# A change to a kernel

A Trainium2 kernel in Tile. Each change is traced through the code before it is run; then its result is given, and at the end why.

## The inputs

From the reference program:

~~~python
kernel_name = 'mk_gnn_preln_d2_gnn_r8_d3d61d'
~~~

The reference program's inputs, by name, type and shape:

~~~text
x: float32 [1250, 1024]
src: int32 [20000]
dst: int32 [20000]
edge_weight: float32 [20000]
L0_gnn_wenc: float32 [500, 1024]
L0_gnn_benc: float32 [500]
L0_gnn_wdec: float32 [1024, 500]
L0_gnn_bdec: float32 [1024]
L0_gnn_conv_weight: float32 [500, 500]
L0_gnn_lin_weight: float32 [500, 500]
L1_gnn_W: float32 [1024, 1024]
L1_gnn_b: float32 [1024]
~~~

## The kernel

This version passes the check below. Parts that the changes do not touch are left out, as marked.

~~~python
from contextlib import ExitStack
import concourse.bass as bass
import concourse.tile as tile
from concourse import mybir
from concourse.masks import make_identity
from concourse._compat import with_exitstack
F32 = mybir.dt.float32
FR = mybir.dt.float32r
F16 = mybir.dt.float16
BF16 = mybir.dt.bfloat16
I32 = mybir.dt.int32
AF = mybir.ActivationFunctionType
OP = mybir.AluOpType
AX = mybir.AxisListType
P = 128
EPS = 1e-5
MAGIC = 1.5 * 2.0**23
N_BIG = 18
N_MID = 14
WARM = 18
ORDER = {
    (0, -1): "stats 0, stats 1 0, stats 1 1, highv 0, low 0, lowp 1, norm 0 0, highv 1, norm 0 1, "
             "lowp 3, norm 1 0, norm 1 1, half 0 0, half 1 0, lowp 2, stats 2 0, stats 2 1, half 0 1, "
             "high 2, half 1 1, lowp 4",
    (0, 0): "stats 3 0, stats 3 1, lowp 5, stats 4, norm 2, high 3",
    (0, 3): "half 2 0, norm 3",
    (0, 4): "half 2 1",
    (0, 5): "low 7, lowp 6, stats 5, half 3 1, half 3 0",
    (0, 6): "norm 4",
    (0, 9): "stats 6",
    (1, 0): "norm 5",
    (1, 2): "half 5 0, stats 7, half 4 1",
    (1, 3): "starts 0",
    (1, 4): "norm 6, half 4 0, norm 7, load 8",
    (1, 6): "half 5 1, load 9",
    (1, 7): "stats 8, starts 1",
    (2, 0): "half 6 1, stats 9",
    (2, 4): "lin, starts 2, norm 8, half 6 0",
    (2, 5): "half 7 0, norm 9",
    (2, 6): "rows, half 7 1",
    (3, 0): "half 8 1",
    (3, 1): "half 8 0",
    (3, 3): "half 9 0, gather, half 9 1",
    (3, 4): "fields",
    (3, 6): "keys",
    (4, 1): "splitlin, columns",
    (4, 4): "work",
    (4, 5): "work",
    (4, 6): "work, count",
    (4, 7): "conv",
}
@with_exitstack
def kernel_body(
    ctx: ExitStack,
    tc: tile.TileContext,
    x: bass.AP,
    src: bass.AP,
    dst: bass.AP,
    edge_weight: bass.AP,
    wencT: bass.AP,
    benc: bass.AP,
    wdecT: bass.AP,
    bdec: bass.AP,
    conv: bass.AP,
    linT: bass.AP,
    w1T: bass.AP,
    b1: bass.AP,
    out: bass.AP,
):
    nc = tc.nc
    N, D = x.shape
    E = src.shape[0]
    EMB = conv.shape[0]
    T = 125
    NT = N // T
    KD = D // P
    EC = EMB // T
    CH = 2 * T
    NCH = N // CH
    HALF = D // 2
    GS = 5
    NG = N // GS
    NB = NG // T
    GRAN = 8
    WIN = P
    NW = (E - WIN) // GRAN + 1
    NS = E // GRAN
    PB = 5
    APARTS = ((0, 4), (4, 4), (8, 2))
    const = ctx.enter_context(tc.tile_pool(name="const", bufs=1))
    mem = ctx.enter_context(tc.tile_pool(name="mem", bufs=1))
    small = ctx.enter_context(tc.tile_pool(name="small", bufs=4))
    dram = ctx.enter_context(tc.tile_pool(name="dram", bufs=1, space=bass.MemoryType.DRAM))
    ps_acc = ctx.enter_context(tc.tile_pool(name="ps_acc", bufs=4, space=bass.MemoryType.PSUM))
    ps_t = ctx.enter_context(tc.tile_pool(name="ps_t", bufs=2, space=bass.MemoryType.PSUM))
    ps_oh = ctx.enter_context(tc.tile_pool(name="ps_oh", bufs=2, space=bass.MemoryType.PSUM))
    class Slots:
        def __init__(self, tag, n):
            self.tag = tag
            self.free = list(range(n))
            self.of = {}
        def tile(self, shape, dtype, name):
            i = self.free.pop(0)
            t = mem.tile(shape, dtype, tag=f"{self.tag}{i}", name=name)
            self.of[name] = i
            return t
        def give(self, *names):
            for name in names:
                self.free.append(self.of.pop(name))
    big = Slots("big", N_BIG)
    mid = Slots("mid", N_MID)
    win = dram.tile([NW, 3, WIN], F32, name="win")
    x1_d = dram.tile([NT, P, D], F32, name="x1_d")
    c_d = dram.tile([NT, P, N], BF16, name="c_d")
    dinv_d = dram.tile([N], F32, name="dinv_d")
    def move(dst_, src_):
        n = dst_.shape[0]
        m = n - n % 16
        nc.sync.dma_start(dst_[:m], src_[:m])
        if m < n:
            nc.sync.dma_start(dst_[m:], src_[m:])
    wenc = []
    wenc_v = wencT.rearrange("(k p) e -> p k e", p=P)
    xs = {}
    def rows(a, t):
        return a[: min(P, N - t * T)]
    def load_x(t):
        xs[t] = mid.tile([P, D], F32, f"x{t}")
        pieces = 2 if t < 2 else 1
        for i in range(pieces):
            cs = slice(i * D // pieces, (i + 1) * D // pieces)
            move(rows(xs[t], t)[:, cs], rows(x[t * T :, :], t)[:, cs])
    in_order = ExitStack()
    in_order.enter_context(tc.manual_schedule())
    load_x(0)
    load_x(1)
    wencf = [mid.tile([P, 2, EMB], F32, f"wencf{j}") for j in range(KD // 2)]
    for j, f in enumerate(wencf):
        nc.sync.dma_start(f, wenc_v[:, 2 * j : 2 * j + 2, :])
        if j > 0:
            load_x(j + 1)
    benc_sb = const.tile([T, EC], F32, name="benc_sb")
    nc.sync.dma_start(benc_sb, benc)
    dsb = const.tile([T, NS // T, GRAN], I32, name="dsb")
    for t in range(5, 8):
        load_x(t)
    for i, a in enumerate((src, dst, edge_weight)):
        v = bass.AP(a.tensor, a.offset, [[GRAN, NW], [1, WIN]])
        if a.dtype != F32:
            v = v.bitcast(F32)
        move(win[:, i, :], v)
    nc.sync.dma_start(dsb, dst.rearrange("(p j g) -> p j g", p=T, g=GRAN))
    half_neg = const.tile([P, NT], F32, name="half_neg")
    nc.vector.memset(half_neg, -0.5)
    table = const.tile([P, 1], F32, name="table")
    nc.scalar.activation(table, half_neg[:, 0:1], AF.Sigmoid)
    idle = const.tile([P, 512], BF16, name="idle")
    nc.vector.memset(idle, 0.0)
    warm = ps_oh.tile([P, 512], F32, tag="poh", name="warm")
    for _ in range(WARM):
        nc.tensor.matmul(warm, idle[:, :P], idle, start=True, stop=True)
    ident = const.tile([P, P], F32, name="ident")
    make_identity(nc, ident)
    ident_b = const.tile([P, P], BF16, name="ident_b")
    nc.vector.tensor_copy(ident_b, ident)
    ones_b = const.tile([P, 1], BF16, name="ones_b")
    nc.vector.memset(ones_b, 1.0)
    ones_f = const.tile([P, 1], F32, name="ones_f")
    nc.vector.memset(ones_f, 1.0)
    ints = mid.tile([P, 512], I32, "ints")
    nc.gpsimd.iota(ints[:, :NG], pattern=[[GS, NG]], base=0, channel_multiplier=0)
    thr = const.tile([P, NG], F16, name="thr")
    nc.vector.tensor_copy(thr, ints[:, :NG])
    nc.gpsimd.iota(ints[:, NG : NG + P], pattern=[[1, P]], base=0, channel_multiplier=0)
    cols = const.tile([P, P], BF16, name="cols")
    nc.vector.tensor_copy(cols, ints[:, NG : NG + P])
    nc.gpsimd.iota(
        ints[:T, NG + P : NG + P + NB], pattern=[[GS * T, NB]], base=0, channel_multiplier=GS
    )
    base_f = const.tile([T, NB], F32, name="base_f")
    nc.vector.tensor_copy(base_f, ints[:T, NG + P : NG + P + NB])
    mid.give("ints")
    def stats(xt, mv):
        st = small.tile([T, 2, 6], F32, name="st")
        for i in range(2):
            nc.vector.bn_stats(st[:, i, :], xt[:T, i * HALF : (i + 1) * HALF])
        nc.vector.bn_aggr(mv, st)
    def root(mv, rs):
        ve = small.tile([T, 1], F32, name="ve")
        nc.vector.tensor_scalar_add(ve, mv[:, 1:2], EPS)
        nc.gpsimd.tensor_tensor(rs[:, 0:1], ve, half_neg[:T, 0:1], op=OP.pow)
    def shift(mv, rs):
        nc.vector.scalar_tensor_tensor(
            rs[:, 1:2], mv[:, 0:1], -1.0, rs[:, 0:1], op0=OP.mult, op1=OP.mult
        )
    def relu(to, xt, rs):
        nc.scalar.activation(to, xt, AF.Relu, bias=rs[:, 1:2], scale=rs[:, 0:1])
    def half_transposed(t, q, pool=ps_t, tag="pt"):
        hi, lo = hn[t // 2]
        at = slice(t % 2 * T, (t % 2 + 1) * T)
        p = pool.tile([P, 512], F32, tag=tag, name="pt")[:, : 4 * T].rearrange("p (k n) -> p k n", k=4)
        for k in range(4):
            kk = 4 * q + k
            nc.tensor.transpose(p[:, k, :], xs[t][:T, kk * P : (kk + 1) * P], ident[:T, :T])
        ks = slice(4 * q, 4 * q + 4)
        nc.scalar.copy(hi[:, ks, at], p)
        nc.vector.tensor_sub(lo[:, ks, at], p, hi[:, ks, at])
    hn = {}
    def begin_chunk(c):
        hn[c] = tuple(big.tile([P, KD, CH], FR, f"hn{s}{c}") for s in "hl")
    norms = {}
    def row_stats(t, *halves):
        if t not in norms:
            norms[t] = [small.tile([T, n], F32, name=s) for s, n in (("st", 12), ("mv", 2), ("rs", 2))]
        st, mv, rs = norms[t]
        st = st.rearrange("p (i s) -> p i s", i=2)
        for i in halves or range(2):
            nc.vector.bn_stats(st[:, i, :], xs[t][:T, i * HALF : (i + 1) * HALF])
        if 0 not in halves:
            nc.vector.bn_aggr(mv, st)
            ve = small.tile([T, 2], F32, name="ve")
            nc.gpsimd.tensor_scalar(ve[:, 0:1], mv[:, 1:2], EPS, None, op0=OP.add)
            nc.gpsimd.tensor_scalar(ve[:, 1:2], mv[:, 0:1], -1.0, None, op0=OP.mult)
            nc.gpsimd.tensor_tensor(rs[:, 0:1], ve[:, 0:1], half_neg[:T, 0:1], op=OP.pow)
            nc.gpsimd.tensor_tensor(rs[:, 1:2], ve[:, 1:2], rs[:, 0:1], op=OP.mult)
    def normed(t, *halves):
        for i in halves or (slice(0, D),):
            at = i if not halves else slice(i * HALF, (i + 1) * HALF)
            relu(xs[t][:T, at], xs[t][:T, at], norms[t][2])
    wenc.extend(big.tile([P, 2, 2, EMB], FR, f"wenc{j}") for j in range(KD // 2))
    def high_wenc(j, copy=nc.scalar.copy):
        copy(wenc[j][:, 0], wencf[j])
    lows = []
    def low_wenc(k, low=nc.vector):
        j, i = divmod(k, 2)
        low.tensor_sub(wenc[j][:, 1, i], wencf[j][:, i], wenc[j][:, 0, i])
        lows.append(j)
        if lows.count(j) == 2:
            mid.give(f"wencf{j}")
    def pairs(ap):
        names = "abcdef"[: len(ap.shape) - 1]
        return ap.rearrange(f"{' '.join(names)} (y z) -> {' '.join(names)} y z", z=2)
    PARTS = ((0, 0), (0, 1), (1, 0))
    def product(p, terms, between=None):
        for part, (i, j) in enumerate(PARTS):
            for n, (left, right) in enumerate(terms):
                nc.tensor.matmul(
                    p, left[i], right[j],
                    start=(part == 0 and n == 0), stop=(part == 2 and n == len(terms) - 1),
                )
            if part == 1 and between:
                between()
    edges = {}
    def edge_starts(h):
        nj = NS // T // 2
        both = edges.setdefault("both", [])
        if h == 0:
            edges["smp"] = const.tile([T, NS // T, 2], F16, name="smp")
            nc.vector.tensor_copy(edges["smp"], dsb[:, :, 0:1].to_broadcast([T, NS // T, 2]))
        smp = edges["smp"]
        if h < 2:
            c = big.tile([T, nj, NG], BF16, f"cmp{h}")
            nc.vector.tensor_tensor(
                pairs(c), pairs(thr[:T]).unsqueeze(1).to_broadcast([T, nj, NG // 2, 2]),
                smp[:, h * nj : (h + 1) * nj].unsqueeze(2).to_broadcast([T, nj, NG // 2, 2]),
                op=OP.is_gt,
            )
            both.append(c)
        else:
            c, half = both[0], nj // 2
            nc.vector.tensor_add(c, c, both[1])
            nc.vector.tensor_add(c[:, :half], c[:, :half], c[:, half:])
            edges["below"] = c
    def edge_rows():
        c = edges["below"]
        half = c.shape[1] // 2
        ps = ps_t.tile([P, 512], F32, tag="pt", name="pstart")
        for b in range(NB):
            for j in range(half):
# ... lines 280 to 282 left out
                )
        big.give("cmp0", "cmp1")
        sf = const.tile([T, NB], F32, name="sf")
        row = const.tile([T, NB], I32, name="row")
# ... lines 287 to 289 left out
    def edge_gather():
        row = edges["row"]
        ed = big.tile([T, NB, 3, WIN], F32, "ed")
        for b in range(NB):
            nc.gpsimd.indirect_dma_start(
                out=ed[:, b].rearrange("p f e -> p (f e)"), out_offset=None,
                in_=win.rearrange("r f e -> r (f e)"),
                in_offset=bass.IndirectOffsetOnAxis(ap=row[:, b : b + 1], axis=0),
            )
        edges["ed"] = ed
    def edge_fields():
        ed = edges["ed"]
        wk = edges["wk"] = big.tile([T, 7, NB, WIN], F32, "wk")
        sf, df, dd, m, a, key, r = (wk[:, i] for i in range(7))
        f5 = edges["f5"] = mid.tile([T, NB, 5, WIN], BF16, "f5")
        hit = edges["hits"] = const.tile([T, 1], F32, name="hit")
# ... lines 306 to 324 left out
    def edge_keys():
        wk, f5 = edges["wk"], edges["f5"]
        sf, df, dd, m, a, key, r = (wk[:, i] for i in range(7))
        nc.vector.scalar_tensor_tensor(f5[:, :, 0, :], a, -float(T), sf, op0=OP.mult, op1=OP.add)
        nc.vector.scalar_tensor_tensor(key, a, float(GS), dd, op0=OP.mult, op1=OP.add)
        nc.vector.scalar_tensor_tensor(key, key, 1.0, m, op0=OP.add, op1=OP.mult)
        nc.vector.tensor_scalar(f5[:, :, 1, :], key, -1.0, None, op0=OP.add)
        big.give("ed", "wk")
    def edge_columns():
        f5 = edges["f5"]
        eb = const.tile([P, NG, 2], BF16, name="eb")
        ed4 = mid.tile([P, NG * 8], BF16, "ed4")
        ek = ed4[:, : NG * 2].rearrange("p (g z) -> p g z", z=2)
        ew = ed4[:, NG * 2 :].rearrange("p (g q z) -> p g q z", q=3, z=2)
        for b in range(NB):
            p = ps_t.tile([P, 5, T + 1], BF16, tag="pt", name=f"pe{b}")
# ... lines 341 to 351 left out
    def edge_count():
        hp = ps_t.tile([P, 4, T], F32, tag="pt", name="hp")
        nc.tensor.matmul(hp[:1, 0, 0:1], edges["hits"], ones_f[:T], start=True, stop=True)
        hit_i = const.tile([1, 1], I32, name="hit_i")
        nc.vector.tensor_copy(hit_i, hp[:1, 0, 0:1])
        edges["hit"] = hit_i
    A = {}
    C = {}
    degp = const.tile([T, NT, NT], F32, name="degp")
    M = GS * NT
    STEPS = CH // (PB * GS)
    built = []
    def one_hots(n):
        gs = slice(n * PB, (n + 1) * PB)
        eb, ek, ew = edges["eb"], edges["ek"], edges["ew"]
        t = mid.tile([P, PB * (P + 4 * M)], BF16, f"oh{n}")
# ... lines 368 to 383 left out
    def adjacency():
        n, bo, mv = built.pop(0)
        c, i = divmod(n, STEPS)
        if i == 0:
            A[c] = [big.tile([T, 2, m, CH], FR, f"A{c}_{q}") for q, (_, m) in enumerate(APARTS)]
        p = ps_oh.tile([P, 512], F32, tag="poh", name="poh")[:, : PB * 2 * M].rearrange(
# ... lines 390 to 411 left out
        if k == 0:
            C[j] = mid.tile([P, NT, T], BF16, f"cnt{j}")
# ... lines 414 to 426 left out
    def edge_work(n):
        owed[0] += n
        while owed[0] >= 1 - 1e-6 and (todo or built):
            owed[0] -= 1
            if todo:
                one_hots(todo.pop(0))
            if len(built) > 2 or not todo:
                adjacency()
    hT = {}
    def encoded(c, ec, p):
        hf = mid.tile([T, CH], F32, f"hf{c}_{ec}")
        nc.scalar.activation(
            hf, p[:T, :CH], AF.Sigmoid, bias=benc_sb[:, ec : ec + 1], scale=1.0
        )
        nc.scalar.copy(hT[c][:, 0, ec, :], hf)
        nc.vector.tensor_sub(hT[c][:, 1, ec, :], hf, hT[c][:, 0, ec, :])
        mid.give(f"hf{c}_{ec}")
    def encode(c, between):
        hi, lo = hn[c]
        hT[c] = big.tile([T, 2, EC, CH], FR, f"hT{c}")
        def left(k, ec, s):
            return wenc[k // 2][:, s, k % 2, ec * T : (ec + 1) * T]
        if c == 0:
            ps = [ps_acc.tile([P, 512], F32, tag="acc", name="penc") for _ in range(EC)]
            def multiply(ec, k, which=range(3)):
                for n in which:
                    i, j = PARTS[n]
                    nc.tensor.matmul(
                        ps[ec][:T, :CH], left(k, ec, i), hn[c][j][:, k, :],
                        start=(k == 0 and n == 0), stop=(k == KD - 1 and n == 2),
                    )
# ... lines 458 to 471 left out
        else:
            for ec in range(EC):
                p = ps_acc.tile([P, 512], F32, tag="acc", name="penc")
# ... lines 475 to 480 left out
                between(2 * ec + 1)
        big.give(f"hnh{c}", f"hnl{c}")
    staged = {}
    def load(n, view, name, extra=None):
        f = mid.tile([P, 1024], F32, f"{name}f")
        size = 1
        for w in view.shape[1:]:
            size *= w
        fv = f[:n, :size]
        if len(view.shape) == 3:
            fv = fv.rearrange("p (a b) -> p a b", a=view.shape[1])
        move(fv, view)
        if extra is not None:
            nc.sync.dma_start(f[n : n + 1, :size], extra.rearrange("(a b) -> a b", a=1))
            n += 1
        staged[name] = (f[:n, :size], n, size)
    def split(name, low):
        f, n, size = staged.pop(name)
        w = big.tile([n, 2, size], FR, name)
        nc.scalar.copy(w[:, 0], f)
        low.tensor_sub(w[:, 1], f, w[:, 0])
        mid.give(f"{name}f")
        return w
    def load_square(ap, name):
        v = ap.rearrange("(k p) e -> p k e", p=T)
        for j in range(2):
            load(T, v[:, 2 * j : 2 * j + 2, :], f"{name}{j}")
    def split_square(name):
        ws = [split(f"{name}{j}", nc.gpsimd) for j in range(2)]
        return lambda k, s: ws[k // 2][:, s, (k % 2) * EMB : (k % 2 + 1) * EMB]
    hl = {}
    h2 = {}
    def linear(c, lin, between):
        hl[c] = mid.tile([T, EC, CH], F32, f"hl{c}")
        for ec in range(EC):
            es = slice(ec * T, (ec + 1) * T)
            p = ps_acc.tile([P, 512], F32, tag="acc", name="plin")
# ... lines 518 to 526 left out
    def convolve(c, cv, between):
        h2[c] = big.tile([T, 2, 2, EMB], FR, f"h2_{c}")
        for i in range(2):
            p = ps_acc.tile([P, 512], F32, tag="acc", name="pconv")
# ... lines 531 to 540 left out
            between()
        big.give(f"hT{c}")
    aggT = {}
    def aggregate(c, between):
        agg = aggT[c] = big.tile([T + 1, 2, EC, CH], FR, f"agg{c}")
        nc.gpsimd.memset(agg[96:, 0, 0, :].bitcast(F32), 1.0)
        nc.gpsimd.memset(agg[96:, 1, 0, :].bitcast(F32), 0.0)
        for ec in range(EC):
            es = slice(ec * T, (ec + 1) * T)
            p = ps_acc.tile([P, 512], F32, tag="acc", name="pagg")
# ... lines 551 to 565 left out
            between()
        big.give(*(f"A{c}_{i}" for i in range(len(APARTS))))
        mid.give(f"hl{c}")
    parts = {}
    halves = []
    def half(t, q):
        half_transposed(t, q, *((ps_oh, "poh") if t == 1 else (ps_t, "pt")))
        halves.append(t)
        if halves.count(t) == 2:
            mid.give(f"x{t}")
    def split_lin():
        parts["lin"] = split_square("lin")
# ... lines 578 to 586 left out
    def between(slot):
        for step in ORDER.get(slot, "").split(", "):
            if step:
                name, *args = step.split()
                what[name](*map(int, args))
# ... lines 592 to 599 left out
    lin = parts["lin"]
    big.give(*(f"wenc{j}" for j in range(KD // 2)))
    for c in range(NCH):
        linear(c, lin, lambda: edge_work(0.8))
        if c == 1:
            cv = split_square("conv")
    big.give("lin0", "lin1")
    for c in range(NCH):
        convolve(c, cv, lambda: edge_work(1))
    big.give("conv0", "conv1")
    wdec_v = wdecT.rearrange("(k p) e -> p k e", p=T)
    wdec = []
    for c in range(NCH):
# ... lines 613 to 620 left out
        elif c == 3:
            wdec.extend(split(f"wdec{k}", nc.gpsimd) for k in range(EC))
            load_x(1)
    big.give(*(f"h2_{c}" for c in range(NCH)))
    mid.give("ed4")
    dinv = const.tile([T, NT], F32, name="dinv")
    deg = const.tile([T, NT], F32, name="deg")
    nc.vector.tensor_reduce(deg, degp, AX.X, OP.add)
    nc.gpsimd.tensor_tensor(dinv, deg, half_neg[:T], op=OP.pow)
    nc.sync.dma_start(dinv_d.rearrange("(t p) -> p t", p=T), dinv)
    CPARTS = ((0, 4), (4, 4), (8, 2))
    ct, cr = {}, {}
    sc = const.tile([T, NT], F32, name="sc")
    def load_counts(c):
        for t in (2 * c, 2 * c + 1):
            cr[t] = mid.tile([P, N], BF16, f"cr{t}")
            move(cr[t], c_d[t])
    def begin_counts(c):
        ct[c] = [mid.tile([T, m, CH], FR, f"ct{c}_{q}") for q, (_, m) in enumerate(CPARTS)]
    def counts(c, n):
        i, q = divmod(n, 3)
        t = 2 * c + i
        k0, m = CPARTS[q]
        p = ps_t.tile([P, 4, 2 * T], BF16, tag="pt", name="pct")
        for k in range(m):
            nc.tensor.transpose(
                p[:T, k, :T], cr[t][:T, (k0 + k) * T : (k0 + k + 1) * T], ident_b[:T, :T]
            )
        nc.scalar.copy(ct[c][q][:, :, i * T : (i + 1) * T], p[:T, :m, :T])
    def bias_factor(t):
        sp = small.tile([T, 2], F32, name="sp")
        for q in range(2):
            junk = mid.tile([T, N // 2], F32, f"junk{t}_{q}")
# ... lines 654 to 663 left out
    rs2 = const.tile([T, NT, 2], F32, name="rs2")
    y, yf, w1 = {}, {}, []
    w1_v = w1T.rearrange("(k p) e -> p k e", p=P)
    b1_sb = mid.tile([T, D], F32, "b1")
    dinv_b = [mid.tile([T, N // 2], F32, f"dinv_b{q}") for q in range(2)]
    def low_of_y(t):
        nc.vector.tensor_sub(y[t][:, 1], yf[t], y[t][:, 0])
        mid.give(f"yf{t}")
    for t in range(NT):
# ... lines 673 to 675 left out
        for half in range(2):
            cs = slice(half * HALF, (half + 1) * HALF)
            p = ps_acc.tile([P, 512], F32, tag="acc", name="pdec")
# ... lines 679 to 689 left out
            if 5 <= t < 8:
                counts(0, 2 * (t - 5) + half)
        if t + 2 < NT:
            load_x(t + 2)
        mv = small.tile([T, 2], F32, name="mv")
        rs = rs2[:, t, :]
        stats(xt, mv)
        root(mv, rs)
        move(rows(x1_d[t], t), rows(xs[t], t))
        if 0 < t < NT - 1:
            low_of_y(t - 1)
        shift(mv, rs)
        nc.vector.tensor_scalar(rs, rs, dinv[:, t : t + 1], None, op0=OP.mult)
        if t == NT - 1:
            low_of_y(t - 1)
        yf[t] = mid.tile([T, D], F32, f"yf{t}")
        y[t] = big.tile([T, 2, D], FR, f"y{t}")
        relu(yf[t], xt, rs)
        nc.scalar.copy(y[t][:, 0], yf[t])
        mid.give(f"x{t}")
        if i == 1:
            big.give(f"agg{c}")
        if t == 2:
            nc.sync.dma_start(b1_sb, b1.partition_broadcast(T))
            for q in range(2):
                nc.sync.dma_start(
                    dinv_b[q],
                    dinv_d[q * (N // 2) : (q + 1) * (N // 2)].partition_broadcast(T),
                )
        elif t == 3:
            load_counts(0)
            begin_counts(0)
        if 4 <= t < 7:
            load(P, w1_v[:, t - 4, :], f"w1_{t - 4}")
        if 6 <= t < 9:
            w1.append(split(f"w1_{t - 6}", nc.gpsimd))
    low_of_y(NT - 1)
    big.give(*(f"wdec{k}" for k in range(EC)))
    for k in range(len(w1), 6):
        load(P, w1_v[:, k, :], f"w1_{k}")
        w1.append(split(f"w1_{k}", nc.vector if k < 5 else nc.gpsimd))
    z = {}
    def gathered(c):
        z[c] = [mid.tile([P, 2, 2, CH], FR, f"z{c}_{q}") for q in range(KD // 2)]
        ps = {}
        def multiply(ms, ks):
            for k in ks:
                for m in ms:
                    for s in range(2):
                        nc.tensor.matmul(
                            ps[m][:, :CH], y[k][:, s, m * P : (m + 1) * P],
                            ct[c][k // 4][:, k % 4, :],
                            start=(k == 0 and s == 0), stop=(k == NT - 1 and s == 1),
                        )
        def begin(m, pool=ps_acc, tag="acc"):
            ps[m] = pool.tile([P, 512], F32, tag=tag, name="pz")
        def end(m):
            p, zt = ps.pop(m), z[c][m // 2]
            nc.scalar.copy(zt[:, 0, m % 2, :], p[:, :CH])
            nc.vector.tensor_sub(zt[:, 1, m % 2, :], p[:, :CH], zt[:, 0, m % 2, :])
        first = 6 if c == 0 else 0
        if first:
            for m in range(first):
                begin(m, *((ps_oh, "poh") if m < 2 else (ps_acc, "acc")))
            multiply(range(4), range(4))
            multiply(range(4, first), range(4))
            multiply(range(first), range(4, NT - 2))
            for m in (*range(2, first), 0, 1):
                multiply([m], range(NT - 2, NT))
                end(m)
        for m in range(first, KD):
            begin(m)
            multiply([m], range(NT))
            end(m)
        mid.give(*(f"ct{c}_{q}" for q in range(len(CPARTS))))
    def finish(c):
        x1 = {}
        for t in (2 * c, 2 * c + 1):
            r = mid.tile([P, D], F32, f"res{t}")
            move(rows(r, t), rows(x1_d[t], t))
            x1[t] = r[:T]
            nc.vector.scalar_tensor_tensor(
                x1[t], b1_sb, sc[:, t : t + 1], x1[t], op0=OP.mult, op1=OP.add
            )
        units = [(2 * c + i, slice(h * HALF, (h + 1) * HALF)) for i in range(2) for h in range(2)]
        if c == NCH - 1:
            t, cs = units.pop()
            middle = cs.start + HALF // 2
            units += [(t, slice(cs.start, middle)), (t, slice(middle, cs.stop))]
        ps = [
            (ps_acc if n < 4 else ps_oh).tile([P, 512], F32, tag="acc" if n < 4 else "poh", name="pout")
            for n in range(len(units))
        ]
        def multiply(u, m):
            t, cs = units[u]
            for n, (i, j) in enumerate(PARTS):
                nc.tensor.matmul(
                    ps[u][:T, : cs.stop - cs.start], z[c][m // 2][:, i, m % 2, (t % 2) * T : (t % 2 + 1) * T],
                    w1[m][:, j, cs],
                    start=(m == 0 and n == 0), stop=(m == KD - 1 and n == 2),
                )
        more = c + 1 < NCH
        if more:
            begin_counts(c + 1)
        for m in range(KD // 2):
            for u in range(len(units)):
                multiply(u, m)
            if more:
                counts(c + 1, m)
        for u, (t, cs) in enumerate(units):
            for m in range(KD // 2, KD):
                multiply(u, m)
            if more and u < 2:
                counts(c + 1, 4 + u)
            nc.vector.scalar_tensor_tensor(
                x1[t][:, cs], ps[u][:T, : cs.stop - cs.start], dinv[:, t : t + 1], x1[t][:, cs],
                op0=OP.mult, op1=OP.add,
            )
            move(out[t * T : (t + 1) * T, cs], x1[t][:, cs])
        mid.give(*(f"res{2 * c + i}" for i in range(2)), *(f"z{c}_{q}" for q in range(KD // 2)))
    for c in range(NCH):
        if c + 1 < NCH:
            load_counts(c + 1)
        gathered(c)
        if c == 0:
            for k in range(6, KD):
                load(P, w1_v[:, k, :], f"w1_{k}")
                w1.append(split(f"w1_{k}", nc.vector))
            bias_factor(0)
            bias_factor(1)
        finish(c)
        if c + 1 < NCH:
            bias_factor(2 * c + 2)
            bias_factor(2 * c + 3)
    return nc.values_load(edges["hit"], min_val=0, max_val=E)
TABLES = 2
BLK = 8
EARLIER = 1024.0
@with_exitstack
def tile_any_edges(
    ctx: ExitStack,
    tc: tile.TileContext,
    x: bass.AP,
    src: bass.AP,
    dst: bass.AP,
    edge_weight: bass.AP,
    wencT: bass.AP,
    benc: bass.AP,
    wdecT: bass.AP,
    bdec: bass.AP,
    conv: bass.AP,
    linT: bass.AP,
    w1T: bass.AP,
    b1: bass.AP,
    out: bass.AP,
):
    nc = tc.nc
    N, D = x.shape
    E = src.shape[0]
    EMB = conv.shape[0]
    NN = N * N
    NT = -(-N // P)
    KD = D // P
    EC = 4
    EP = EMB // EC
    HALF = D // 2
    NC = -(-E // P)
    node_tiles = [(t * P, min(P, N - t * P)) for t in range(NT)]
    node_chunks = [(t, node_tiles[t : t + 4]) for t in range(0, NT, 4)]
    const = ctx.enter_context(tc.tile_pool(name="const", bufs=1))
    small = ctx.enter_context(tc.tile_pool(name="small", bufs=3))
    dram = ctx.enter_context(tc.tile_pool(name="dram", bufs=1, space=bass.MemoryType.DRAM))
    ps_acc = ctx.enter_context(tc.tile_pool(name="ps_acc", bufs=4, space=bass.MemoryType.PSUM))
    ps_t = ctx.enter_context(tc.tile_pool(name="ps_t", bufs=2, space=bass.MemoryType.PSUM))
    ps_mm = ctx.enter_context(tc.tile_pool(name="ps_mm", bufs=2, space=bass.MemoryType.PSUM))
    tables = [dram.tile([NN + P, 2], F32, name=f"table{r}") for r in range(TABLES)]
    key_d = dram.tile([NC, P], F32, name="key_d")
    ident = const.tile([P, P], F32, name="ident")
    make_identity(nc, ident)
    eps = const.tile([P, 1], F32, name="eps")
    nc.vector.memset(eps, EPS)
    x1 = [const.tile([P, D], F32, name=f"x1_{t}") for t in range(NT)]
    hh = const.tile([P, EC * N + NT * EMB], F32, tag="hh", name="hh")
    hlT = hh[:EP, : EC * N].rearrange("p (c n) -> p c n", c=EC)
    h2 = hh[:, EC * N :].rearrange("p (t e) -> p t e", t=NT)
    wts = const.tile([P, KD * EMB + 2 * EC * EMB], F32, tag="wts", name="wts")
    wenc_sb = wts[:, : KD * EMB].rearrange("p (k e) -> p k e", k=KD)
    conv_sb = wts[:EP, KD * EMB : KD * EMB + EC * EMB].rearrange("p (k e) -> p k e", k=EC)
    lin_sb = wts[:EP, KD * EMB + EC * EMB :].rearrange("p (k e) -> p k e", k=EC)
    wdec_sb = const.tile([EP, EC, D], F32, name="wdec_sb")
    benc_sb = const.tile([EP, EC], F32, name="benc_sb")
    bias_d = const.tile([P, D], F32, tag="bias", name="bias_d")
    def layernorm_stats(t, pt, mv):
        st = small.tile([P, 2, 6], F32, name="st")
        for i in range(2):
            nc.vector.bn_stats(st[:pt, i, :], x1[t][:pt, i * HALF : (i + 1) * HALF])
        nc.vector.bn_aggr(mv, st[:pt])
    def layernorm_scale(n, m, mv, rs):
        nc.scalar.activation(rs[:n, :m, 0], mv[:n, :m, 1], AF.Sqrt, bias=eps[:n], scale=1.0)
        nc.vector.reciprocal(rs[:n, :m, 0], rs[:n, :m, 0])
        nc.vector.scalar_tensor_tensor(
            rs[:n, :m, 1], mv[:n, :m, 0], -1.0, rs[:n, :m, 0], op0=OP.mult, op1=OP.mult
        )
    with tc.tile_pool(name="first", bufs=2) as work, tc.tile_pool(name="edges", bufs=1) as ep:
        zeros = ep.tile([P, N], F32, name="zeros")
        nc.gpsimd.memset(zeros, 0.0)
        ndiff = ep.tile([P, P], I32, name="ndiff")
        nc.gpsimd.iota(ndiff, pattern=[[1, P]], base=0, channel_multiplier=-1)
        spare_i = ep.tile([P, 1], I32, name="spare_i")
        nc.gpsimd.iota(spare_i, pattern=[[0, 1]], base=NN, channel_multiplier=1)
        for r in range(TABLES):
            rows = tables[r][:NN, :].rearrange("(s d) c -> s (d c)", s=N)
            for t, (n0, pt) in enumerate(node_tiles):
                for i in range(2):
                    nc.scalar.dma_start(rows[n0 : n0 + pt, i * N : (i + 1) * N], zeros[:pt, :])
            nc.scalar.dma_start(tables[r][NN:, :], zeros[:, :2])
        full, tail = E // P, E % P
        keycol = ep.tile([P, NC], F32, name="keycol")
        for c0 in range(0, NC, P):
            n = min(P, NC - c0)
            nf = min(n, full - c0)
            ids = []
            for what, arr in (("s", src), ("d", dst)):
                e = work.tile([P, P], I32, tag=f"edge_{what}", name=f"edge_{what}{c0}")
                if nf < n:
                    nc.vector.memset(e, 0)
                    nc.sync.dma_start(
                        e[nf:n, :tail], arr[full * P :].rearrange("(a b) -> a b", a=1)
                    )
                nc.sync.dma_start(
                    e[:nf, :], arr[c0 * P : (c0 + nf) * P].rearrange("(a b) -> a b", b=P)
                )
                ids.append(e)
            key = work.tile([P, P], F32, name=f"key{c0}", tag="key")
            nc.vector.scalar_tensor_tensor(
                key[:n], ids[0][:n], float(N), ids[1][:n], op0=OP.mult, op1=OP.add
            )
            nc.sync.dma_start(key_d[c0 : c0 + n, :], key[:n])
            pk = ps_t.tile([P, 4, P], F32, tag="pt", name=f"pk{c0}")
            nc.tensor.transpose(pk[:, 0, :n], key[:n, :], ident[:n, :n])
            nc.vector.tensor_copy(keycol[:, c0 : c0 + n], pk[:, 0, :n])
        count_w = ep.tile([P, P], F32, name="count_w")
        nc.vector.tensor_scalar(count_w, ndiff, 0.0, EARLIER, op0=OP.is_lt, op1=OP.mult)
        nc.vector.tensor_scalar_add(count_w, count_w, 1.0)
        spare = ep.tile([P, 1], F32, name="spare")
        nc.vector.tensor_copy(spare, spare_i)
        to_spare = ep.tile([P, NC], F32, name="to_spare")
        nc.vector.tensor_scalar(to_spare, keycol, -1.0, spare, op0=OP.mult, op1=OP.add)
        rows_of = {}
        def load_edges(b):
            c0 = b * BLK
            n = min(E, (c0 + BLK) * P) - c0 * P
            kb = work.tile([P, BLK * P], F32, tag="kb", name=f"kb{b}")
            wb = work.tile([P, BLK * P], F32, tag="wb", name=f"wb{b}")
            nc.sync.dma_start(
                kb[:, :n], key_d.rearrange("c p -> (c p)")[c0 * P : c0 * P + n].partition_broadcast(P)
            )
            nc.sync.dma_start(wb[:, :n], edge_weight[c0 * P : c0 * P + n].partition_broadcast(P))
            rows_of[b] = kb, wb
        def scatter(b):
            c0 = b * BLK
            kb, wb = rows_of.pop(b)
            val = ep.tile([P, BLK, 2], F32, tag="val", bufs=4, name=f"val{b}")
            spared = ep.tile([P, BLK], F32, tag="spared", bufs=2, name=f"spared{b}")
            idx = ep.tile([P, BLK], I32, tag="idx", bufs=4, name=f"idx{b}")
            chunks = [(c, min(P, E - c * P)) for c in range(c0, min(c0 + BLK, NC))]
            for c, w in chunks:
                j = c - c0
                for i, by in enumerate((wb[:w, j * P : j * P + w], count_w[:w, :w])):
                    same = ep.tile([P, P], F32, tag="same", bufs=2, name=f"same{c}_{i}")
                    nc.vector.scalar_tensor_tensor(
                        same[:w, :w], kb[:w, j * P : j * P + w], keycol[:w, c : c + 1], by,
                        op0=OP.is_equal, op1=OP.mult, accum_out=val[:w, j, i : i + 1],
                    )
            for w in sorted({w for _, w in chunks}, reverse=True):
                c = [c for c, v in chunks if v == w]
                j, cs = slice(c[0] - c0, c[-1] + 1 - c0), slice(c[0], c[-1] + 1)
                nc.vector.scalar_tensor_tensor(
                    spared[:w, j], val[:w, j, 1], EARLIER, to_spare[:w, cs],
                    op0=OP.is_ge, op1=OP.mult,
                )
                nc.vector.tensor_add(idx[:w, j], spared[:w, j], keycol[:w, cs])
            for c, w in chunks:
                nc.gpsimd.indirect_dma_start(
                    out=tables[c % TABLES][:, :],
                    out_offset=bass.IndirectOffsetOnAxis(ap=idx[:w, c - c0 : c - c0 + 1], axis=0),
                    in_=val[:w, c - c0, :],
                    in_offset=None,
                    compute_op=OP.add,
                )
        nb = -(-NC // BLK)
        load_edges(0)
        load_edges(1)
        for t, (n0, pt) in enumerate(node_tiles):
            nc.sync.dma_start(x1[t][:pt], x[n0 : n0 + pt, :])
        nc.sync.dma_start(wenc_sb, wencT.rearrange("(k p) e -> p k e", p=P))
        nc.sync.dma_start(benc_sb, benc)
        nc.sync.dma_start(conv_sb, conv.rearrange("(k p) e -> p k e", p=EP))
        nc.sync.dma_start(lin_sb, linT.rearrange("(k p) e -> p k e", p=EP))
        nc.sync.dma_start(bias_d, bdec.partition_broadcast(P))
        nc.sync.dma_start(wdec_sb, wdecT.rearrange("(k p) e -> p k e", p=EP))
        done = [0]
        def edges(n):
            for b in range(done[0], min(done[0] + n, nb)):
                scatter(b)
                if b + 2 < nb:
                    load_edges(b + 2)
            done[0] += n
        edges(2)
        mv = ep.tile([P, NT, 2], F32, name="mv1")
        nc.vector.memset(mv, 0.0)
        rs = ep.tile([P, NT, 2], F32, name="rs1")
        for t, (n0, pt) in enumerate(node_tiles):
            layernorm_stats(t, pt, mv[:pt, t, :])
            if t % 2:
                edges(1)
        layernorm_scale(P, NT, mv, rs)
        hT = ep.tile([EP, EC, N], F32, name="hT")
        for c0, tiles in [(t, node_tiles[t : t + 2]) for t in range(0, NT, 2)]:
            nodes = sum(pt for _, pt in tiles)
            m0 = tiles[0][0]
            hnT = work.tile([P, KD, 2 * P], F32, tag="hnT", name=f"hnT{c0}")
            for i, (n0, pt) in enumerate(tiles):
                t = c0 + i
                hn = work.tile([P, D], F32, tag="hn", name=f"hn{t}")
                nc.scalar.activation(
                    hn[:pt], x1[t][:pt], AF.Relu, bias=rs[:pt, t, 1:2], scale=rs[:pt, t, 0:1]
                )
                nc.vector.tensor_add(x1[t][:pt], x1[t][:pt], bias_d[:pt])
                for g in range(2):
                    p = ps_t.tile([P, 4, P], F32, tag="pt", name=f"pt{t}_{g}")
                    for k in range(4):
                        kk = 4 * g + k
                        nc.tensor.transpose(
                            p[:, k, :pt], hn[:pt, kk * P : (kk + 1) * P], ident[:pt, :pt]
# ... lines 1025 to 1028 left out
            for ec in range(EC):
                p = ps_acc.tile([P, 512], F32, tag="acc", name=f"ph{c0}_{ec}")
# ... lines 1031 to 1039 left out
            for i, (n0, pt) in enumerate(tiles):
                p = ps_mm.tile([P, 512], F32, tag="mm", name=f"ph2_{c0 + i}")
# ... lines 1042 to 1047 left out
            for ec in range(EC):
                p = ps_acc.tile([P, 512], F32, tag="acc", name=f"pl{c0}_{ec}")
# ... lines 1050 to 1057 left out
    w1_sb = const.tile([P, KD, D], F32, tag="wts", name="w1_sb")
    nc.sync.dma_start(w1_sb, w1T.rearrange("(k p) e -> p k e", p=P))
    bias_1 = const.tile([P, D], F32, tag="bias", name="bias_1")
    nc.sync.dma_start(bias_1, b1.partition_broadcast(P))
    second = ctx.enter_context(tc.tile_pool(name="second", bufs=1))
    cT = second.tile([P, NT, N], F32, name="cT")
    degp = second.tile([P, NT, len(node_chunks)], F32, name="degp")
    nc.vector.memset(degp, 0.0)
    mv2 = second.tile([P, NT, 2], F32, name="mv2")
    nc.vector.memset(mv2, 0.0)
    rs2 = second.tile([P, NT, 2], F32, name="rs2")
    for n, (t0, tiles) in enumerate(node_chunks):
        m0 = tiles[0][0]
        nodes = sum(pt for _, pt in tiles)
        acc = [ps_acc.tile([P, 512], F32, tag="acc", name=f"pa{n}_{ec}") for ec in range(EC)]
        for s, (s0, sp) in enumerate(node_tiles):
            parts = []
            for r in range(TABLES):
                raw = second.tile([P, 512, 2], F32, tag="raw", bufs=4, name=f"raw{n}_{s}_{r}")
                view = tables[r][:NN, :].rearrange("(s d) c -> s d c", s=N)
                nc.sync.dma_start(raw[:sp, :nodes, :], view[s0 : s0 + sp, m0 : m0 + nodes, :])
                parts.append(raw)
            raw = parts[0]
# ... lines 1081 to 1088 left out
            p = ps_t.tile([P, 4, P], F32, tag="pt", name=f"pc{n}_{s}")
# ... lines 1090 to 1098 left out
        aggT = second.tile([EP, EC, 512], F32, tag="aggT", name=f"aggT{n}")
# ... lines 1100 to 1103 left out
        for i, (n0, pt) in enumerate(tiles):
            t = t0 + i
            for half in range(2):
                p = ps_mm.tile([P, 512], F32, tag="mm", name=f"pd{t}_{half}")
# ... lines 1108 to 1118 left out
    dinv = second.tile([P, NT], F32, name="dinv")
# ... lines 1120 to 1124 left out
    g = const.tile([P, NT, D], F32, tag="hh", name="g")
    for t, (n0, pt) in enumerate(node_tiles):
        hn = second.tile([P, D], F32, tag="raw", bufs=4, name=f"hn2_{t}")
# ... lines 1128 to 1130 left out
        hnT = second.tile([P, KD, P], F32, tag="raw", bufs=4, name=f"hn2T_{t}")
        for q in range(2):
            p = ps_t.tile([P, 4, P], F32, tag="pt", name=f"pt2_{t}_{q}")
# ... lines 1134 to 1139 left out
        for half in range(2):
            cols = slice(half * HALF, (half + 1) * HALF)
            p = ps_mm.tile([P, 512], F32, tag="mm", name=f"pg{t}_{half}")
# ... lines 1143 to 1149 left out
    for t, (n0, pt) in enumerate(node_tiles):
        o = second.tile([P, D], F32, tag="raw", bufs=4, name=f"o{t}")
        for half in range(2):
            cols = slice(half * HALF, (half + 1) * HALF)
            p = ps_acc.tile([P, 512], F32, tag="acc", name=f"po{t}_{half}")
# ... lines 1155 to 1162 left out
            )
        nc.sync.dma_start(out[n0 : n0 + pt, :], o[:pt])
def kernel(x, src, dst, edge_weight, L0_gnn_wenc, L0_gnn_benc, L0_gnn_wdec, L0_gnn_bdec,
           L0_gnn_conv_weight, L0_gnn_lin_weight, L1_gnn_W, L1_gnn_b):
# ... lines 1167 to 1178 left out
    for name, a in ins.items():
        a = _np.ascontiguousarray(a)
        arrays[f"in_{name}_dram"] = a
        args.append(nc.dram_tensor(f"in_{name}_dram", a.shape, mybir.dt.from_np(a.dtype), kind="ExternalInput").ap())
    args.append(nc.dram_tensor("out_0_dram", tuple(x.shape), F32, kind="ExternalOutput").ap())
    with tile.TileContext(nc, schedule_with_timeline_sim=True) as tc:
        held = kernel_body(tc, *args)
        with tc.If(held < ins["src"].shape[0]):
            tile_any_edges(tc, *args)
    r = _run(nc, [arrays], core_ids=[0])
    return r.results[0]["out_0_dram"]
~~~

## The check

Each version is built for the chip and then run in the instruction-level simulator with its race detector on. The run must end, and the outputs must be finite and agree with the reference within bounds. A version can fail by a data race, a semaphore race, a deadlock, NaN or inf, wrong values, a read of memory that it has not written, or a refusal by the build. The simulator fills memory that was never written with NaN and refuses most reads of bytes that still belong to an earlier tile. Tile gives a tile its slot at its first write; tiles of one tag take their slots in the order in which the code first writes them, while other ready work may be reordered; a deadlock over slots is found when the kernel is built.

## Change 1, to the kernel above

~~~diff
--- before.py
+++ after.py
@@ -87,28 +87,31 @@
     NS = E // GRAN
     PB = 5
     APARTS = ((0, 4), (4, 4), (8, 2))
+    BASE = -(-nc.sbuf_base // 32) * 32
+    slab = ctx.enter_context(nc.sbuf_tensor("slab", [P, (N_BIG * 8000 + N_MID * 4096) // 4], F32))
     const = ctx.enter_context(tc.tile_pool(name="const", bufs=1))
-    mem = ctx.enter_context(tc.tile_pool(name="mem", bufs=1))
     small = ctx.enter_context(tc.tile_pool(name="small", bufs=4))
     dram = ctx.enter_context(tc.tile_pool(name="dram", bufs=1, space=bass.MemoryType.DRAM))
     ps_acc = ctx.enter_context(tc.tile_pool(name="ps_acc", bufs=4, space=bass.MemoryType.PSUM))
     ps_t = ctx.enter_context(tc.tile_pool(name="ps_t", bufs=2, space=bass.MemoryType.PSUM))
     ps_oh = ctx.enter_context(tc.tile_pool(name="ps_oh", bufs=2, space=bass.MemoryType.PSUM))
     class Slots:
-        def __init__(self, tag, n):
-            self.tag = tag
+        serial = 0
+        def __init__(self, base, size, n):
+            self.base, self.size = base, size
             self.free = list(range(n))
             self.of = {}
         def tile(self, shape, dtype, name):
             i = self.free.pop(0)
-            t = mem.tile(shape, dtype, tag=f"{self.tag}{i}", name=name)
+            Slots.serial += 1
+            t = nc.alloc_sbuf_tensor_at(f"{name}_{Slots.serial}", shape, dtype, offset=self.base + i * self.size)
             self.of[name] = i
-            return t
+            return t.ap() if callable(t.ap) else t.ap
         def give(self, *names):
             for name in names:
                 self.free.append(self.of.pop(name))
-    big = Slots("big", N_BIG)
-    mid = Slots("mid", N_MID)
+    big = Slots(BASE, 8000, N_BIG)
+    mid = Slots(BASE + 8000 * N_BIG, 4096, N_MID)
     win = dram.tile([NW, 3, WIN], F32, name="win")
     x1_d = dram.tile([NT, P, D], F32, name="x1_d")
     c_d = dram.tile([NT, P, N], BF16, name="c_d")
@@ -852,6 +855,7 @@
     KD = D // P
     EC = 4
     EP = EMB // EC
+    tc.strict_bb_all_engine_barrier()
     HALF = D // 2
     NC = -(-E // P)
     node_tiles = [(t * P, min(P, N - t * P)) for t in range(NT)]
~~~

### Trace

1. The diff, hunk by hunk.
 - `BASE` rounds `nc.sbuf_base` up to 32. `slab` reserves (18·8000 + 14·4096) bytes = 201344 per partition.
 - Pool `mem` goes, and with it the tags `big0..17` and `mid0..13`.
 - `Slots.__init__` now holds a base and a stride: 8000 for `big`, 4096 for `mid`.
 - `Slots.tile` returns an access pattern of a raw tensor from `alloc_sbuf_tensor_at`, at `base + i * size`, with a serial in its name. `give` is unchanged.
 - `tile_any_edges` gains `tc.strict_bb_all_engine_barrier()` after `EP = EMB // EC`.

2. Sizes of the kernel. `T = 125`, and `EC = EMB // T` with `EC` = 4 gives EMB = 500. `KD`: the order table uses `high` up to 3 and `low`/`lowp` up to 7, and `half_transposed` takes `kk = 4*q + k` with q 0 or 1, so KD = 8 and D = 1024. N: stats run over t = 0..9, so NT = 10, CH = 250, NCH = 5.

3. Does every `mid` tile fit 4096 bytes? `x{t}` is 1024·4 = 4096. `wencf` is 2·500·4 = 4000. `z` is 2·2·250·4 = 4000, `ct` at most 4·250·4 = 4000, and `oh` is 5·(128 + 200)·2 = 3280. The staging tile `[P, 1024]` F32 is 4096. The mid stride is sufficient.

4. Does every `big` tile fit 8000 bytes?
 - `hn`: 8·250·4 = 8000. `wenc`: 2·2·500·4 = 8000. `agg` and `hT`: 2·4·250·4 = 8000. `wk`: 7·2·128·4 = 7168.
 - `y[t] = big.tile([T, 2, D], FR, ...)`: 2·1024·4 = 8192. `split` for `wdec{k}` and `w1_{k}` has size 1024, so `[n, 2, size]` is also 8192.
 These run 192 bytes past the stride. Under the old pool the tag took the size of its largest tile, so this fitted. Now the low part's last 48 columns share bytes with the first 48 fp32 of slot i+1, or of mid slot 0 when i = 17.

5. Does that overlap touch live data? In `y`, `y[t][:, 1]` occupies bytes 4096..8191. In `gathered`, the stationary slice with m = 7, s = 1 reads columns 896..1023, including the shared 48. All ten `y` and the eight `w1` are kept to the end: 18 tiles for 18 slots, so near the end every slot is filled and every adjacent pair overlaps. For a pair in slots i and i+1, `nc.scalar.copy(w[:, 0], f)` or `nc.scalar.copy(y[t][:, 0], yf[t])` writes the upper tile's first bytes, and the `tensor_sub` into part 1 of the lower tile writes the same bytes. Whichever comes second spoils the other. If these accesses happen to be ordered, the result is wrong; if not, the two writes race.

6. What ordered slot reuse before, and what does now? Before, a second tile with tag `mid3` waited for the release of the first, which depends on all accessors. Python's `give` only changes a list; it emits no instruction. Now each use of a slot is a tensor with its own name (`{name}_{serial}`), outside every pool, so no release exists. What remains is the history of accesses, which is described as kept per tile, with bank overlap judged within a tensor. Nothing printed ties `x0_1` to another tensor at the same address.

7. First trips of `mid`. `x0`, `x1` take slots 0, 1; `wencf0..3` take 2..5; `x2..x4` take 6..8; `x5..x7` take 9..11; `ints` takes 12. `mid.give("ints")` leaves the list [13, 12]. The next requests take 13, then 12, then slots returned by `wencf` and `x`. Could true data chains order each reuse anyway? `ints` is read by early vector copies, and a later scalar write of `hf` probably lies behind them. That case may close; it does not cover all.

8. A middle trip with no chain: the decode loop. `relu(yf[t], xt, rs)` reads `x{t}` on ScalarE, then `mid.give(f"x{t}")`. `low_of_y` reads `yf` on VectorE and gives its slot. Later `load_x(t + 2)` or `load(P, w1_v[...])` issues `nc.sync.dma_start` into a recycled slot. Its source is an input in DRAM, so the DMA needs no computed value. With no release and a different tensor name, the sync queue has no wait on the ScalarE or VectorE read. That is a write after read left unordered. Even in-order issue on sync says nothing of other engines, which the Trainium skill calls unsynchronised (NeuronCore Architecture).

9. A second such place: `aggregate` does `agg = aggT[c] = big.tile(...)` then `nc.gpsimd.memset(agg[96:, 0, 0, :].bitcast(F32), 1.0)`. The memset has no input. Its slot came from tiles such as `hT` or the `A` tiles, read by TensorE matmuls. Nothing makes GpSimd wait for those reads. `finish` adds a third: `res{t}` is loaded from `x1_d`, whose write was long ago, into a slot whose last user may be `junk` or `ct`; `ct` is read by TensorE.

10. Is the access inside one tensor still tracked? If raw tensors have access history, load then use is ordered; if they have none, the very first `load_x(0)` against `bn_stats` is unordered. Both readings leave step 8 open. Only tracking by physical address across tensors would close it, and then step 5 would still give finite wrong numbers.

11. The added barrier. It sits inside the `tc.If` body, after `kernel_body`'s slab and pools closed. It is meant to separate the slab's accesses from the fallback's tiles at the same addresses, and does nothing within `kernel_body`. All engines reach the same block, so no deadlock follows. Space: the slab is 3456 bytes smaller than 18·8192 + 14·4096, so capacity does not worsen. Whether the builder accepts an allocation inside the slab is not shown. The bodies of `adjacency`, `aggregate`, `one_hots` and others are partly left out and are not needed here.

12. Weighing. Two faults stand: reuse across differently named raw tensors with no release, met from the first recycled slots onward; and the 8192-byte tiles on an 8000-byte stride, met from the `wdec`, `y` and `w1` tiles. The first is earlier and is what the race detector looks for; the second would be wrong values if address tracking existed. The forecast is a data race, with wrong values as the runner-up.

Verdict before the run: it fails with a data race (chance of passing: 4 in 100).

### Result

The version read memory that it had not written, or went out of bounds.

~~~text
RuntimeError: Attempt to read data for sbuf tensor A4_2_149_3041 (id: 214) accessed memory that's potentially conflicting with
  - wdec0_163_3558 (line 107, id: 228)
~~~

## Trying a fix

Step 4 found this fault: `wdec0`, 8192 bytes on the change's 8000-byte stride, spills 192 bytes into the next slot, where the 4000-byte `A4_2` is still to be read. The stride, slab size and `mid` base all need 8192; smaller tiles would lose the low parts.

~~~diff
--- before.py
+++ after.py
@@ -89,5 +89,5 @@
     APARTS = ((0, 4), (4, 4), (8, 2))
     BASE = -(-nc.sbuf_base // 32) * 32
-    slab = ctx.enter_context(nc.sbuf_tensor("slab", [P, (N_BIG * 8000 + N_MID * 4096) // 4], F32))
+    slab = ctx.enter_context(nc.sbuf_tensor("slab", [P, (N_BIG * 8192 + N_MID * 4096) // 4], F32))
     const = ctx.enter_context(tc.tile_pool(name="const", bufs=1))
     small = ctx.enter_context(tc.tile_pool(name="small", bufs=4))
@@ -111,6 +111,6 @@
             for name in names:
                 self.free.append(self.of.pop(name))
-    big = Slots(BASE, 8000, N_BIG)
-    mid = Slots(BASE + 8000 * N_BIG, 4096, N_MID)
+    big = Slots(BASE, 8192, N_BIG)
+    mid = Slots(BASE + 8192 * N_BIG, 4096, N_MID)
     win = dram.tile([NW, 3, WIN], F32, name="win")
     x1_d = dram.tile([NT, P, D], F32, name="x1_d")
~~~

Every printed `big` tile then ends inside its slot, and `mid` begins past slot 17. The slab grows by 3456 bytes to 204800, the total that the old tags needed, so space should hold. Slot reuse by raw tensors must be ordered by their bytes; the failed run reached `wdec0` after many reuses without refusing one. A race hidden behind the overrun remains the main risk. Chance of passing: 80 in 100.

The patched version passed the check.

The run confirms the 8192-byte stride: the refusal is gone and no race shows behind it. The patched version was not run on a chip. The patch cures the fault and gives up only 3456 bytes per partition. It keeps the raw tensors and adds no order. "smaller tiles would lose the low parts" overstates: a tile cut to 8000 bytes would lose only the last 48 columns of its low part.

## Why change 1 failed

The check refuses most reads of bytes that still belong to another tile. Before the change the pool sized each tag to its largest tile, so a tile of 8192 bytes had its whole slot. A fixed stride carries no such guarantee. A chip would be harmed too wherever the split's write lands before those reads: the split of `wdec0` overwrites values that `aggregate(4)` has still to read. The calls of `aggregate`, and part of the code that decides the slots, are in left-out lines. That `A4_2` lay in the slot just above `wdec0` is inferred from the message, the sizes and the run of the patch.

The trace in hindsight. Step 4 had the 192-byte spill, but step 5 placed it only "near the end every slot is filled", among `y` and `w1`. It never asked what was live above `wdec0` when split. `elif c == 3:` with `wdec.extend(split(...))`, beside `big.give(*(f"A{c}_{i}" ...))` at the end of `aggregate`, points to `A4` still being held, and the message confirms it. Step 5 also offered only wrong values or a race, and steps 10 and 12 repeat that slip; the run was refused at the read.

Steps 6, 8 and 9 took a missing pool release to mean no ordering, and so did step 10's "Both readings leave step 8 open" and the first of step 12's two faults. For tensors that `alloc_sbuf_tensor_at` placed on shared bytes under different names, Tile orders accesses like overlapping accesses to one tensor, each after the conflicting ones that come earlier in the code. The patched version keeps the same raw tensors and reuse of slots, and no race is reported, which agrees with that rule. Step 10 named tracking by address as a possibility, yet step 12 ranked the race first. The certain overlap should have come first.

To carry over. When a pool whose slots grow to the largest tile is replaced by fixed offsets, compare every tile's bytes with the stride. For each tile that exceeds it, list what is live in the next slot.
